# First-stage input prefetch: the next batch's input load and first layer norm move into the current batch's expert phase, with the load order and semaphore counts reworked

A Trainium2 kernel in raw Bass, reviewed for correctness before it was run.

## The reference

~~~python
import numpy as np
import jax
import jax.numpy as jnp
def _softmax(x, axis=-1):
    return jax.nn.softmax(x, axis=axis)
def _gelu(x):
    return jax.nn.gelu(x, approximate=True)
def _silu(x):
    return jax.nn.silu(x)
def _sigmoid(x):
    return jax.nn.sigmoid(x)
def _layernorm(x, axis=-1, eps=1e-05):
    m = jnp.mean(x, axis=axis, keepdims=True)
    v = jnp.var(x, axis=axis, keepdims=True)
    return (x - m) / jnp.sqrt(v + eps)
def _scatter_add(tgt, idx, src, axis=0):
    return tgt.at[idx].add(src)
def _segment_sum(src, seg, n):
    return jax.ops.segment_sum(src, seg, n)
kernel_name = 'mk_seq_preln_d2_jaxref_r8_ea971b'
def setup_inputs(seed: int=0):
    np.random.seed(seed)
    _w = jnp.asarray
    def _L0_attn_setup():
        import jax, jax.numpy as jnp
        import numpy as np
        HIDDEN = 256
        NUM_HEADS = 6
        HEAD_V = 64
        VALUE_DIM = NUM_HEADS * HEAD_V
        CONV_K = 4
        PHASE_BASE = 10000.0
        EPS = 1e-05
        def _causal_depthwise_conv(x, w):
            B, T, C = x.shape
            K = w.shape[1]
            xp = jnp.pad(x, ((0, 0), (K - 1, 0), (0, 0)))
            y = jnp.zeros_like(x)
            for j in range(K):
                y = y + xp[:, j:j + T, :] * w[:, j]
            return y
        def _rotate(x, ang):
            cos = jnp.cos(ang)
            sin = jnp.sin(ang)
            xe = x[..., ::2]
            xo = x[..., 1::2]
            ye = xe * cos - xo * sin
            yo = xo * cos + xe * sin
            return jnp.stack([ye, yo], axis=-1).reshape(x.shape)
        def _forward(hidden_states, Wq, Wk, Wv, Wa, Wb, Wg, Wo, conv_q, conv_k, conv_v, rms_w):
            B, T, _ = hidden_states.shape
            H, D = (NUM_HEADS, HEAD_V)
            inv_freq = 1.0 / PHASE_BASE ** (jnp.arange(0, D, 2, dtype=jnp.float32) / D)
            q = _causal_depthwise_conv(hidden_states @ Wq, conv_q).reshape(B, T, H, D)
            k = _causal_depthwise_conv(hidden_states @ Wk, conv_k).reshape(B, T, H, D)
            v = _causal_depthwise_conv(hidden_states @ Wv, conv_v).reshape(B, T, H, D)
            theta = q[..., ::2] * inv_freq
            psi = k[..., ::2] * inv_freq
            phi = theta - jnp.concatenate([jnp.zeros_like(theta[:, :1]), theta[:, :-1]], axis=1)
            alpha = jax.nn.sigmoid(hidden_states @ Wa)
            beta = jax.nn.sigmoid(hidden_states @ Wb)
            tm = lambda a: jnp.moveaxis(a, 1, 0)
            xs = (tm(theta), tm(psi), tm(phi), tm(v), tm(alpha), tm(beta))
            def step(state, inp):
                th, ps, ph, vt, at, bt = inp
                retained = _rotate(state, ph) * at[..., None]
                write = _rotate(vt, ps)
                new_state = retained + bt[..., None] * write
                out_t = _rotate(new_state, -th)
                return (new_state, out_t)
            state0 = jnp.zeros((B, H, D), hidden_states.dtype)
            _, out = jax.lax.scan(step, state0, xs)
            out = jnp.moveaxis(out, 0, 1)
            g = (hidden_states @ Wg).reshape(B, T, H, D)
            rms = jax.lax.rsqrt(jnp.mean(jnp.square(out), axis=-1, keepdims=True) + EPS)
            o = out * rms * rms_w * jax.nn.silu(g)
            return o.reshape(B, T, VALUE_DIM) @ Wo
        key = jax.random.key(seed)
        ks = jax.random.split(key, 12)
        s = 0.02
        return {'hidden_states': jax.random.normal(ks[0], (2, 256, HIDDEN), jnp.float32), 'Wq': jax.random.normal(ks[1], (HIDDEN, VALUE_DIM), jnp.float32) * s, 'Wk': jax.random.normal(ks[2], (HIDDEN, VALUE_DIM), jnp.float32) * s, 'Wv': jax.random.normal(ks[3], (HIDDEN, VALUE_DIM), jnp.float32) * s, 'Wa': jax.random.normal(ks[4], (HIDDEN, NUM_HEADS), jnp.float32) * s, 'Wb': jax.random.normal(ks[5], (HIDDEN, NUM_HEADS), jnp.float32) * s, 'Wg': jax.random.normal(ks[6], (HIDDEN, VALUE_DIM), jnp.float32) * s, 'Wo': jax.random.normal(ks[7], (VALUE_DIM, HIDDEN), jnp.float32) * s, 'conv_q': jax.random.normal(ks[8], (VALUE_DIM, CONV_K), jnp.float32) * s, 'conv_k': jax.random.normal(ks[9], (VALUE_DIM, CONV_K), jnp.float32) * s, 'conv_v': jax.random.normal(ks[10], (VALUE_DIM, CONV_K), jnp.float32) * s, 'rms_w': jnp.ones((HEAD_V,), jnp.float32)}
    _L0_attn_in = _L0_attn_setup()
    def _L0_ffn_setup():
        import jax, jax.numpy as jnp
        import numpy as np
        B, S, H = (4, 128, 256)
        E = 16
        K = 2
        I = 128
        N_SHARED = 2
        I_SHARED = I * N_SHARED
        RATIO = 0.1
        EPS = 1e-09
        def _swiglu(x, wg, wu, wd):
            return jax.nn.silu(x @ wg) * (x @ wu) @ wd
        key = jax.random.key(seed)
        ks = jax.random.split(key, 9)
        scale = 0.02
        x = jax.random.normal(ks[0], (B, S, H), dtype=jnp.float32)
        centroids = jax.random.normal(ks[1], (E, H), dtype=jnp.float32)
        gate_bias = jnp.zeros((E,), dtype=jnp.float32)
        wg_s = jax.random.normal(ks[2], (H, I_SHARED), dtype=jnp.float32) * scale
        wu_s = jax.random.normal(ks[3], (H, I_SHARED), dtype=jnp.float32) * scale
        wd_s = jax.random.normal(ks[4], (I_SHARED, H), dtype=jnp.float32) * scale
        wg = jax.random.normal(ks[5], (E, H, I), dtype=jnp.float32) * scale
        wu = jax.random.normal(ks[6], (E, H, I), dtype=jnp.float32) * scale
        wd = jax.random.normal(ks[7], (E, I, H), dtype=jnp.float32) * scale
        return {'x': x, 'centroids': centroids, 'gate_bias': gate_bias, 'wg_s': wg_s, 'wu_s': wu_s, 'wd_s': wd_s, 'wg': wg, 'wu': wu, 'wd': wd}
    _L0_ffn_in = _L0_ffn_setup()
    def _L1_attn_setup():
        import jax, jax.numpy as jnp
        import numpy as np
        key = jax.random.key(seed)
        ks = jax.random.split(key, 5)
        B, S, D = (1, 512, 256)
        H, Dh = (16, 128)
        scale = 1.0 / np.sqrt(D).astype(np.float32)
        return {'x': jax.random.normal(ks[0], (B, S, D), dtype=jnp.float32), 'W_K': jax.random.normal(ks[1], (H, Dh, D), dtype=jnp.float32) * scale, 'W_Q': jax.random.normal(ks[2], (H, Dh, D), dtype=jnp.float32) * scale, 'W_V': jax.random.normal(ks[3], (H, Dh, D), dtype=jnp.float32) * scale, 'W_O': jax.random.normal(ks[4], (D, H * Dh), dtype=jnp.float32) * scale}
    _L1_attn_in = _L1_attn_setup()
    def _L1_ffn_setup():
        import jax, jax.numpy as jnp
        import numpy as np
        HIDDEN = 256
        INTER = 688
        LUT_SIZE = 16
        def _ghost_linear(x, idx, lut):
            w = lut[idx]
            return jnp.einsum('bsh,oh->bso', x, w)
        key = jax.random.key(seed)
        k_x, k_lut, k_g, k_u, k_d = jax.random.split(key, 5)
        x = jax.random.normal(k_x, (2, 512, HIDDEN), dtype=jnp.float32)
        lut = jax.random.normal(k_lut, (LUT_SIZE,), dtype=jnp.float32) * 0.02
        gate_idx = jax.random.randint(k_g, (INTER, HIDDEN), 0, LUT_SIZE, dtype=jnp.int32)
        up_idx = jax.random.randint(k_u, (INTER, HIDDEN), 0, LUT_SIZE, dtype=jnp.int32)
        down_idx = jax.random.randint(k_d, (HIDDEN, INTER), 0, LUT_SIZE, dtype=jnp.int32)
        return {'x': x, 'lut': lut, 'gate_idx': gate_idx, 'up_idx': up_idx, 'down_idx': down_idx}
    _L1_ffn_in = _L1_ffn_setup()
    _d = {'L0_attn_hidden_states': _L0_attn_in['hidden_states'], 'L0_attn_Wq': _L0_attn_in['Wq'], 'L0_attn_Wk': _L0_attn_in['Wk'], 'L0_attn_Wv': _L0_attn_in['Wv'], 'L0_attn_Wa': _L0_attn_in['Wa'], 'L0_attn_Wb': _L0_attn_in['Wb'], 'L0_attn_Wg': _L0_attn_in['Wg'], 'L0_attn_Wo': _L0_attn_in['Wo'], 'L0_attn_conv_q': _L0_attn_in['conv_q'], 'L0_attn_conv_k': _L0_attn_in['conv_k'], 'L0_attn_conv_v': _L0_attn_in['conv_v'], 'L0_attn_rms_w': _L0_attn_in['rms_w'], 'L0_ffn_centroids': _L0_ffn_in['centroids'], 'L0_ffn_gate_bias': _L0_ffn_in['gate_bias'], 'L0_ffn_wg_s': _L0_ffn_in['wg_s'], 'L0_ffn_wu_s': _L0_ffn_in['wu_s'], 'L0_ffn_wd_s': _L0_ffn_in['wd_s'], 'L0_ffn_wg': _L0_ffn_in['wg'], 'L0_ffn_wu': _L0_ffn_in['wu'], 'L0_ffn_wd': _L0_ffn_in['wd'], 'L1_attn_W_K': _L1_attn_in['W_K'], 'L1_attn_W_Q': _L1_attn_in['W_Q'], 'L1_attn_W_V': _L1_attn_in['W_V'], 'L1_attn_W_O': _L1_attn_in['W_O'], 'L1_ffn_lut': _L1_ffn_in['lut'], 'L1_ffn_gate_idx': _L1_ffn_in['gate_idx'], 'L1_ffn_up_idx': _L1_ffn_in['up_idx'], 'L1_ffn_down_idx': _L1_ffn_in['down_idx']}
    _x0 = _d['L0_attn_hidden_states']
    _d['L0_attn_hidden_states'] = jax.random.normal(jax.random.fold_in(jax.random.key(seed), 1), (8, 512, 256), dtype=_x0.dtype)
    del _x0
    return _d
def reference(L0_attn_hidden_states, L0_attn_Wq, L0_attn_Wk, L0_attn_Wv, L0_attn_Wa, L0_attn_Wb, L0_attn_Wg, L0_attn_Wo, L0_attn_conv_q, L0_attn_conv_k, L0_attn_conv_v, L0_attn_rms_w, L0_ffn_centroids, L0_ffn_gate_bias, L0_ffn_wg_s, L0_ffn_wu_s, L0_ffn_wd_s, L0_ffn_wg, L0_ffn_wu, L0_ffn_wd, L1_attn_W_K, L1_attn_W_Q, L1_attn_W_V, L1_attn_W_O, L1_ffn_lut, L1_ffn_gate_idx, L1_ffn_up_idx, L1_ffn_down_idx):
    def _L0_attn_ref(hidden_states, Wq, Wk, Wv, Wa, Wb, Wg, Wo, conv_q, conv_k, conv_v, rms_w):
        import jax, jax.numpy as jnp
        import numpy as np
        HIDDEN = 256
        NUM_HEADS = 6
        HEAD_V = 64
        VALUE_DIM = NUM_HEADS * HEAD_V
        CONV_K = 4
        PHASE_BASE = 10000.0
        EPS = 1e-05
        def _causal_depthwise_conv(x, w):
            B, T, C = x.shape
            K = w.shape[1]
            xp = jnp.pad(x, ((0, 0), (K - 1, 0), (0, 0)))
            y = jnp.zeros_like(x)
            for j in range(K):
                y = y + xp[:, j:j + T, :] * w[:, j]
            return y
        def _rotate(x, ang):
            cos = jnp.cos(ang)
            sin = jnp.sin(ang)
            xe = x[..., ::2]
            xo = x[..., 1::2]
            ye = xe * cos - xo * sin
            yo = xo * cos + xe * sin
            return jnp.stack([ye, yo], axis=-1).reshape(x.shape)
        def _forward(hidden_states, Wq, Wk, Wv, Wa, Wb, Wg, Wo, conv_q, conv_k, conv_v, rms_w):
            B, T, _ = hidden_states.shape
            H, D = (NUM_HEADS, HEAD_V)
            inv_freq = 1.0 / PHASE_BASE ** (jnp.arange(0, D, 2, dtype=jnp.float32) / D)
            q = _causal_depthwise_conv(hidden_states @ Wq, conv_q).reshape(B, T, H, D)
            k = _causal_depthwise_conv(hidden_states @ Wk, conv_k).reshape(B, T, H, D)
            v = _causal_depthwise_conv(hidden_states @ Wv, conv_v).reshape(B, T, H, D)
            theta = q[..., ::2] * inv_freq
            psi = k[..., ::2] * inv_freq
            phi = theta - jnp.concatenate([jnp.zeros_like(theta[:, :1]), theta[:, :-1]], axis=1)
            alpha = jax.nn.sigmoid(hidden_states @ Wa)
            beta = jax.nn.sigmoid(hidden_states @ Wb)
            tm = lambda a: jnp.moveaxis(a, 1, 0)
            xs = (tm(theta), tm(psi), tm(phi), tm(v), tm(alpha), tm(beta))
            def step(state, inp):
                th, ps, ph, vt, at, bt = inp
                retained = _rotate(state, ph) * at[..., None]
                write = _rotate(vt, ps)
                new_state = retained + bt[..., None] * write
                out_t = _rotate(new_state, -th)
                return (new_state, out_t)
            state0 = jnp.zeros((B, H, D), hidden_states.dtype)
            _, out = jax.lax.scan(step, state0, xs)
            out = jnp.moveaxis(out, 0, 1)
            g = (hidden_states @ Wg).reshape(B, T, H, D)
            rms = jax.lax.rsqrt(jnp.mean(jnp.square(out), axis=-1, keepdims=True) + EPS)
            o = out * rms * rms_w * jax.nn.silu(g)
            return o.reshape(B, T, VALUE_DIM) @ Wo
        return _forward(hidden_states, Wq, Wk, Wv, Wa, Wb, Wg, Wo, conv_q, conv_k, conv_v, rms_w)
    def _L0_ffn_ref(x, centroids, gate_bias, wg_s, wu_s, wd_s, wg, wu, wd):
        import jax, jax.numpy as jnp
        import numpy as np
        B, S, H = (4, 128, 256)
        E = 16
        K = 2
        I = 128
        N_SHARED = 2
        I_SHARED = I * N_SHARED
        RATIO = 0.1
        EPS = 1e-09
        def _swiglu(x, wg, wu, wd):
            return jax.nn.silu(x @ wg) * (x @ wu) @ wd
        shared = _swiglu(x, wg_s, wu_s, wd_s) * RATIO
        affinity = jax.nn.sigmoid(jnp.einsum('bsh,eh->bse', x, centroids))
        biased = affinity + gate_bias
        _, top_idx = jax.lax.top_k(biased, K)
        top_aff = jnp.take_along_axis(affinity, top_idx, axis=-1)
        weights = top_aff / (top_aff.sum(-1, keepdims=True) + EPS)
        mask = (jax.nn.one_hot(top_idx, E, dtype=x.dtype) * weights[..., None]).sum(-2)
        routed = jnp.zeros_like(x)
        for e in range(E):
            routed = routed + mask[..., e:e + 1] * _swiglu(x, wg[e], wu[e], wd[e])
        return shared + routed
    def _L1_attn_ref(x, W_K, W_Q, W_V, W_O):
        import jax, jax.numpy as jnp
        import numpy as np
        b, pos, d_model = x.shape
        d_head = W_K.shape[1]
        k = jnp.einsum('ihd,bpd->biph', W_K, x)
        q = jnp.einsum('ihd,bpd->biph', W_Q, x)
        v = jnp.einsum('ihd,bpd->biph', W_V, x)
        scores = jnp.einsum('biph,biqh->biqp', k, q)
        mask = jnp.tril(jnp.ones((pos, pos), dtype=x.dtype))
        masked = scores * mask - jnp.float32(10000000000.0) * (1.0 - mask)
        attn = jax.nn.softmax(masked / jnp.sqrt(jnp.float32(d_head)), axis=-1)
        z = jnp.einsum('biqp,biph->biqh', attn, v)
        z_flat = jnp.transpose(z, (0, 2, 1, 3)).reshape(b, pos, -1)
        out = jnp.einsum('df,bqf->bqd', W_O, z_flat)
        return out
    def _L1_ffn_ref(x, lut, gate_idx, up_idx, down_idx):
        import jax, jax.numpy as jnp
        import numpy as np
        HIDDEN = 256
        INTER = 688
        LUT_SIZE = 16
        def _ghost_linear(x, idx, lut):
            w = lut[idx]
            return jnp.einsum('bsh,oh->bso', x, w)
        gate = _ghost_linear(x, gate_idx, lut)
        up = _ghost_linear(x, up_idx, lut)
        h = jax.nn.silu(gate) * up
        return _ghost_linear(h, down_idx, lut)
    x = L0_attn_hidden_states
    x = x + _L0_attn_ref(_layernorm(x, axis=-1), L0_attn_Wq, L0_attn_Wk, L0_attn_Wv, L0_attn_Wa, L0_attn_Wb, L0_attn_Wg, L0_attn_Wo, L0_attn_conv_q, L0_attn_conv_k, L0_attn_conv_v, L0_attn_rms_w)
    x = x + _L0_ffn_ref(_layernorm(x, axis=-1), L0_ffn_centroids, L0_ffn_gate_bias, L0_ffn_wg_s, L0_ffn_wu_s, L0_ffn_wd_s, L0_ffn_wg, L0_ffn_wu, L0_ffn_wd)
    x = x + _L1_attn_ref(_layernorm(x, axis=-1), L1_attn_W_K, L1_attn_W_Q, L1_attn_W_V, L1_attn_W_O)
    x = x + _L1_ffn_ref(_layernorm(x, axis=-1), L1_ffn_lut, L1_ffn_gate_idx, L1_ffn_up_idx, L1_ffn_down_idx)
    return x
_drawn_inputs = setup_inputs
def setup_inputs(seed=0):
    import zlib
    import numpy as np
    out = dict(_drawn_inputs(seed))
    spreads = {'L0_attn_rms_w': (1.0, 0.6), 'L0_ffn_gate_bias': (0.0, 0.732)}
    factors = {'L0_attn_Wq': 8.0,
     'L0_attn_Wk': 8.0,
     'L0_attn_Wa': 8.0,
     'L0_attn_Wb': 7.702,
     'L0_attn_conv_q': 8.0,
     'L0_attn_conv_k': 8.0,
     'L0_ffn_centroids': 7.125,
     'L0_ffn_wg_s': 8.0,
     'L0_ffn_wu_s': 8.0,
     'L0_ffn_wd_s': 8.0,
     'L0_ffn_wg': 5.984,
     'L0_ffn_wu': 5.907,
     'L0_ffn_wd': 5.932,
     'L1_ffn_lut': 3.786}
    for name, (base, spread) in spreads.items():
        noise = np.random.default_rng([zlib.crc32(name.encode()), seed]).standard_normal(out[name].shape)
        drawn = base * np.exp(spread * noise) if base else spread * noise
        out[name] = jnp.asarray(drawn.astype(out[name].dtype))
    for name, factor in factors.items():
        out[name] = (out[name] * factor).astype(out[name].dtype)
    return out
~~~

## The kernel before

This version passed the check below.

Parts that the change does not touch are left out, as marked.

~~~python
from contextlib import ExitStack
import math
import numpy as np
import concourse.bass as bass
from concourse import mybir
ALU = mybir.AluOpType
ACT = mybir.ActivationFunctionType
F32 = mybir.dt.float32
F32R = mybir.dt.float32r
BF16 = mybir.dt.bfloat16
I32 = mybir.dt.int32
AX_X = mybir.AxisListType.X
P = 128
NB, T, D = 8, 512, 256
NT = T // P
KD = D // P
HEADS0, PAIRS = 6, 32
HALF = HEADS0 * PAIRS // 2
TAPS = 4
EPS = 1e-5
NEXP, NSHARED = 16, 2
NE = NEXP + NSHARED
SHARED_RATIO = 0.1
NH, DH = 16, 128
NPAIR = NH // 2
QUADS = NH // 4 - 1
SCALE = 1.0 / math.sqrt(DH)
NEG = -1e10
INTER = 688
INTER_PAD = -(-INTER // P) * P
NM = INTER_PAD // P
LUTN = 16
FW = KD * INTER_PAD * 2 + NM * D
LC = FW // NB
TWO_PI = 2 * math.pi
ROUND = 1.5 * 2.0 ** 23
PI_HI = 6.28125
PI_LO = TWO_PI - PI_HI
PI_MAX = 3.1415925
RSQRT_SEED = float(0x5F3759DF)
START = 1
LUT_STEPS = 2
LN_LINKS = 14
L0_LINKS = 50
RC_LINKS = 19
def two_layer_program(nc, x_in, w0, wab, cw, invf, rmsw, wo0, cent, gbias, wexp, iota16, lutk, wpair, fidx, lut, out):
    ctx = ExitStack()
    with ctx:
        def sb(name, shape, dt=F32):
            return ctx.enter_context(nc.sbuf_tensor(name, shape, dt))
        def sem(name):
            return ctx.enter_context(nc.semaphore(name))
        x1 = nc.dram_tensor("x1_between_stages", [NB + 1, T, D], F32, kind="Internal").ap()
        bank = [ctx.enter_context(nc.psum_tensor(f"bank{i}", [P, 512], F32)) for i in range(8)]
# ... lines 55 to 68 left out
        def sb1(name, shape, dt=F32):
            return stage1.enter_context(nc.sbuf_tensor(name, shape, dt))
# ... lines 71 to 151 left out
        s_xn = [sem(f"ln{n}_normalised") for n in range(4)]
        s_hTp = [sem(f"ln{n}_transposed") for n in range(4)]
        s_hTa = [sem(f"ln{n}_copied_by_scalar") for n in range(4)]
        s_hTv = [sem(f"ln{n}_copied_by_vector") for n in range(4)]
        s_lnc = [sem(f"ln{n}_chain") for n in range(4)]
        s_xdone = [sem(f"sublayer{n}_added") for n in range(4)]
        s_pv = sem("l0_projected_for_vector")
        s_pa = sem("l0_projected_for_scalar")
# ... lines 160 to 178 left out
        s_rc = sem("router_chain")
        s_w = [sem(f"expert_gate_up_weights{i}") for i in range(2)]
        s_wd = [sem(f"expert_down_weights{i}") for i in range(2)]
        s_wgh = sem("expert_gate_up_weights_high")
        s_wgl = sem("expert_gate_up_weights_split")
        s_wdh = sem("expert_down_weights_high")
        s_wdl = sem("expert_down_weights_split")
        s_mh = sem("moe_input_high")
        s_ml = sem("moe_input_split")
        s_ah = sem("expert_activation_high")
        s_al = sem("expert_activation_split")
        s_gu = sem("expert_gate_product")
        s_up = sem("expert_up_product")
        s_silu = sem("expert_silu")
        s_act = sem("expert_activation")
        s_dn = sem("expert_down_product")
        s_acc = sem("expert_added")
        s_facc = sem("ffn_weights_moved")
        s_fidx = sem("ffn_indices_loaded")
        s_lut = sem("lut_chain")
# ... lines 199 to 225 left out
        s_o = sem("out_product_bank")
        s_ob = sem("out_product_added")
        s_ri = sem("row_sum_inverted")
        s_fwh = sem("ffn_weights_high")
# ... lines 230 to 237 left out
        CONST_DMAS = 11
        block = ctx.enter_context(nc.Block())
        def rows(ap):
            return ap.rearrange("(n p) d -> p n d", p=P)
        SCORE_BANKS = ((0, 2), (1,), (3,))
        PROB_TILES = ((0,), (1, 3), (2,))
        PROB_COLS = (4 * P, 4 * P, 2 * P)
        def score(i):
            if i == 0:
                return bank[2][:, 3 * P:4 * P]
            return bank[{2: 2, 1: 3, 3: 4}[i]][:, 0:(i + 1) * P]
        def prob_at(j):
            return ((0, 0), (1, 0), (2, 0), (1, 3 * P))[j]
        @block.sync
        def _(sp):
            for dst, src in ((w0s, w0), (wabs, wab), (cws, cw), (invfs, invf), (rmsws, rmsw), (wo0s, wo0),
                             (cents, cent), (gbiass, gbias), (iotas, iota16), (lutks, lutk), (luts, lut)):
                sp.dma_start(dst[:], src).then_inc(s_const, 16)
            sp.dma_start(x1[NB, :, :], x_in[0, :, :]).then_inc(s_pad, 16)
            with sp.Fori(0, NB) as b:
                sp.wait_ge(s_x0free, b + START)
                sp.dma_start(xin[:], rows(x_in[bass.ds(b, 1), :, :].rearrange("a t d -> (a t) d"))).then_inc(s_x0, 16)
                indices = fidx[bass.ds(b, 1), :, :].rearrange("a p n -> (a p) n")
                sp.wait_ge(s_lut, LUT_STEPS * LUTN * b + START)
                sp.dma_start(fidxs[:], indices).then_inc(s_fidx, 16)
                with sp.Fori(0, NE // 2) as i:
                    for p in range(2):
                        w = wexp[bass.ds(2 * i + p, 1), :, :].rearrange("a p n -> (a p) n")
                        gate_up_w, down_w = w[:, 0:2 * D], w[:, 2 * D:]
                        sp.wait_ge(s_wgl, b * NE + 2 * i + (p - 1 + 2 * START))
                        sp.dma_start(wgu[p][:], gate_up_w).then_inc(s_w[p], 16)
                        sp.wait_ge(s_wdl, b * NE + 2 * i + (p - 1 + 2 * START))
                        sp.dma_start(wdn[p][:], down_w).then_inc(s_wd[p], 16)
            sp.wait_ge(s_st1, 16 * NB)
            sp.wait_ge(s_pad, 16)
            def pair_weights(p, w):
                return ((s_wr[p], wraw[p][:, 0:4 * D], w[:, 0:4 * D]),
                        (s_wrv[p], wraw[p][:, 4 * D:6 * D], w[:, 4 * D:6 * D]),
                        (s_wro[p], wraw_o[p][:].rearrange("p h d -> p (h d)"), w[:, 6 * D:]))
            def reload_pair(n, p, w):
                qk, v_, o = pair_weights(p, w)
                sp.wait_ge(s_wq, 2 * n - 2)
                sp.dma_start(qk[1], qk[2]).then_inc(qk[0], 16)
                sp.wait_ge(s_wv, n - 1)
                sp.dma_start(v_[1], v_[2]).then_inc(v_[0], 16)
                sp.wait_ge(s_wo, 2 * n - 2)
                sp.dma_start(o[1], o[2]).then_inc(o[0], 16)
            sp.dma_start(xin[:], rows(x1[0, :, :])).then_inc(s_x1, 16)
            for p in range(2):
                for loaded, dst, src in pair_weights(p, wpair[p]):
                    sp.dma_start(dst, src).then_inc(loaded, 16)
            with sp.Fori(0, NB) as b:
                next_x = rows(x1[bass.ds(b + 1, 1), :, :].rearrange("a t d -> (a t) d"))
                sp.wait_ge(s_x1free, b + 1)
                sp.dma_start(xin[:], next_x).then_inc(s_x1, 16)
                with sp.Fori(1, NPAIR // 2) as i:
                    for p in range(2):
                        reload_pair(b * NPAIR + 2 * i + p, p,
                                    wpair[bass.ds(2 * i + p, 1), :, :].rearrange("a p n -> (a p) n"))
                for p in range(2):
                    reload_pair(b * NPAIR + (NPAIR + p), p, wpair[p])
            for p in range(2):
                for loaded in (s_wr, s_wrv, s_wro):
                    sp.wait_ge(loaded[p], 16 * (NB * NPAIR // 2 + 1))
        @block.gpsimd
        def _(pool):
            for s, n in ((s_kept1, 1), (s_wgl, 2), (s_wdl, 2)):
                pool.sem_inc(s, n * START)
            pool.memset(ident[:], 0.0).then_inc(s_made, 1)
# ... lines 307 to 322 left out
            pool.wait_ge(s_const, 16 * CONST_DMAS)
            with pool.Fori(0, NB) as b:
                def low_gate_up(e, p):
                    pool.wait_ge(s_wgh, b * NE + e + 1)
                    pool.tensor_tensor(wgu2[p][1][:], wgu[p][:], wgu2[p][0][:].bitcast(F32), ALU.subtract
                                       ).then_inc(s_wgl, 1)
                def low_down(e, p):
                    pool.wait_ge(s_wdh, b * NE + e + 1)
                    pool.tensor_tensor(wdn2[p][1][:], wdn[p][:], wdn2[p][0][:].bitcast(F32), ALU.subtract
                                       ).then_inc(s_wdl, 1)
                low_gate_up(0, 0)
                low_gate_up(1, 1)
                low_down(0, 0)
                pool.wait_ge(s_fidx, (b + 1) * 16)
                for e in range(LUTN):
                    n = LUT_STEPS * (b * LUTN + e) + START
                    if e == 0:
                        pool.wait_ge(s_facc, b + START)
                    pool.wait_ge(s_lut, n)
                    pool.tensor_tensor(gate_op[:], ident[:, 0:1], ident[:, 0:1], ALU.subtract)
# ... lines 343 to 350 left out
                for k in range(KD):
                    pool.wait_ge(s_mh, b * KD + k + 1)
                    pool.tensor_tensor(hm2[1][:, k, :], hT[:, k, :], hm2[0][:, k, :].bitcast(F32), ALU.subtract
                                       ).then_inc(s_ml, 1)
                low_down(1, 1)
                low_gate_up(2, 0)
                with pool.Fori(0, NE // 2 - 2) as i:
                    for c in range(2):
                        low_gate_up(2 * i + (c + 3), (c + 1) % 2)
# ... lines 360 to 362 left out
                low_down(NE - 1, 1)
                pool.wait_ge(s_acc, (b + 1) * NE + START)
                pool.dma_start(rows(x1[bass.ds(b, 1), :, :].rearrange("a t d -> (a t) d")), xr[:]).then_inc(s_st1, 16)
                pool.wait_ge(s_st1, b * 16 + 16)
                pool.sem_inc(s_kept1, 1)
# ... lines 368 to 392 left out
        def _(sc):
# ... lines 394 to 397 left out
            def layer_norm_copy(n, b):
                sc.wait_ge(s_hTp[n], b + 1)
                sc.activation(hT[:, 0, :], bank[0][:], ACT.Copy).then_inc(s_hTa[n], 1)
            with sc.Fori(0, NB) as b:
                def high_gate_up(e, p, nload):
                    sc.wait_ge(s_w[p], nload * 16)
                    sc.wait_ge(s_up, b * NE + e - 1 + 2 * START)
                    high(wgu2[p][0][:], wgu[p][:], s_wgh)
                def high_down(e, p, nload):
                    sc.wait_ge(s_wd[p], nload * 16)
                    sc.wait_ge(s_dn, b * NE + e - 1 + 2 * START)
                    high(wdn2[p][0][:], wdn[p][:], s_wdh)
# ... lines 410 to 442 left out
                def silu_expert(e, p):
                    sc.wait_ge(s_gu, b * NE + e + 1)
                    sc.wait_ge(s_act, b * NE + e - 1 + 2 * START)
                    sc.activation(sg[p][:], bank[p][:], ACT.Silu).then_inc(s_silu, 1)
                def high_act(e, p):
                    sc.wait_ge(s_act, b * NE + e + 1 + 2 * START)
                    sc.wait_ge(s_dn, b * NE + e - 1 + 2 * START)
                    high(act2[p][0][:], act[p][:], s_ah)
# ... lines 451 to 469 left out
            def layer_norm_high(n, b, dst, bank0):
                sc.wait_ge(s_hTp[n], b + 1)
                for k in range(KD):
                    high(dst[0][:, k, :], bank[bank0 + k][:], s_hTa[n])
# ... lines 474 to 504 left out
            open_batch(0)
            sc.wait_ge(s_facc, NB + START)
            high(fw2[0][:], fws[:], s_fwh)
            with sc.Fori(0, NB) as b:
                def softmax(g):
                    for n, tiles in enumerate(SCORE_BANKS):
# ... lines 511 to 522 left out
                def head(i, j, last_pair=False, last=False):
# ... lines 524 to 539 left out
                    high_z(g)
                with sc.Fori(0, QUADS) as i:
                    for j in range(4):
                        head(i, j)
# ... lines 544 to 546 left out
                layer_norm_high(3, b, f2, 3)
                def silu(m):
                    sc.wait_ge(s_fg, b * NM + m + 1)
                    if m >= 2:
                        sc.wait_ge(s_fm, b * NM + m - 1)
                    sc.activation(fsg[m % 2][:], bank[m % 2][:], ACT.Silu).then_inc(s_fs, 1)
                silu(0)
                for m in range(NM):
                    if m + 1 < NM:
                        silu(m + 1)
                    sc.wait_ge(s_fm, b * NM + m + 1)
                    high(fa2[0][:, m, :], ft[m % 2][:], s_fh)
                sc.wait_ge(s_xdone[3], b + 1 + START)
                sc.dma_start(rows(out[bass.ds(b, 1), :, :].rearrange("a t d -> (a t) d")), xr[:]).then_inc(s_st2, 16)
            sc.wait_ge(s_st2, 16 * NB + 16)
        @block.vector
        def _(ve_):
            v = ve_
            for s, n in ((s_x0free, 1), (s_acc, 1), (s_ob, 1), (s_xdone[3], 1), (s_act, 2), (s_al, 2), (s_facc, 1)):
                v.sem_inc(s, n * START)
            v.wait_ge(s_const, 16 * CONST_DMAS)
            v.memset(mask[:], SHARED_RATIO).then_inc(s_setup, 1)
            for k in range(KD):
                for j in range(2):
                    v.tensor_copy(wabr[:, k, j].rearrange("p h (a c) -> p (h a) c", c=PAIRS),
                                  wabs[:, k, j, :].unsqueeze(2).to_broadcast([P, HEADS0, PAIRS]))
            v.tensor_scalar(cws[:, 0], cws[:, 0], invfs[:, 0:1], -1.0, ALU.mult, ALU.mult)
            v.tensor_scalar(cws[:, 1], cws[:, 1], invfs[:, 0:1], None, ALU.mult).then_inc(s_setup, 1)
            v.wait_ge(s_setup, 2)
            def rsqrt(n, link, extra):
                link(v.tensor_scalar(ry[:, 0:n].bitcast(I32), va[:, 0:n].bitcast(I32), -0.5, RSQRT_SEED,
                                     ALU.mult, ALU.add))
                for _ in range(3):
                    link(v.tensor_tensor(rt[:, 0:n], ry[:, 0:n], ry[:, 0:n], ALU.mult))
                    link(v.scalar_tensor_tensor(rt[:, 0:n], rt[:, 0:n], -0.5, va[:, 0:n], ALU.mult, ALU.mult))
                    link(v.scalar_tensor_tensor(ry[:, 0:n], rt[:, 0:n], 1.5, ry[:, 0:n], ALU.add, ALU.mult))
            def layer_norm(n, b, src):
# ... lines 584 to 588 left out
                for i in range(NT):
                    ins = v.bn_stats(stats[:, i, :], src[:, i, :])
                link(ins)
                v.tensor_tensor(mv[:, :, 0], stats[:, :, 1], stats[:, :, 4], ALU.add)
                v.tensor_tensor(rt[:, 0:NT], stats[:, :, 1], stats[:, :, 4], ALU.subtract)
                link(v.tensor_tensor(mv[:, :, 1], stats[:, :, 2], stats[:, :, 5], ALU.add))
                v.tensor_scalar(mv[:, :, 0], mv[:, :, 0], 0.5, None, ALU.mult)
                v.tensor_scalar(mv[:, :, 1], mv[:, :, 1], 1.0 / D, EPS, ALU.mult, ALU.add)
                link(v.tensor_tensor(rt[:, 0:NT], rt[:, 0:NT], rt[:, 0:NT], ALU.mult))
                link(v.scalar_tensor_tensor(va[:, 0:NT], rt[:, 0:NT], 0.25, mv[:, :, 1], ALU.mult, ALU.add))
                rsqrt(NT, link, 0)
                assert done[0] == LN_LINKS
                if n == 3:
                    v.wait_ge(s_hTp[2], b + 2)
                for i in range(NT):
                    ins = v.tensor_scalar(xn[:, i, :], src[:, i, :], mv[:, i, 0:1], ry[:, i:i + 1],
                                          ALU.subtract, ALU.mult)
                ins.then_inc(s_xn[n], 1)
                if n < 2:
                    v.wait_ge(s_hTp[n], b + 1)
                    v.tensor_copy(hT[:, 1, :], bank[1][:]).then_inc(s_hTv[n], 1)
            def layer_norm_low(n, b, dst, bank0):
                for k in range(KD):
                    v.wait_ge(s_hTa[n], b * KD + k + 1)
                    low(dst, bank[bank0 + k][:], s_hTv[n], lambda part: part[:, k, :])
            def low(parts, src, done, at=lambda part: part[:], scale=None):
                high_ = at(parts[0]).bitcast(F32)
                if scale is None:
                    v.tensor_tensor(at(parts[1]), src, high_, ALU.subtract).then_inc(done, 1)
                else:
                    v.scalar_tensor_tensor(at(parts[1]), src, scale, high_, ALU.mult, ALU.subtract).then_inc(done, 1)
            with v.Fori(0, NB) as b:
                v.wait_ge(s_x0, (b + 1) * 16)
                layer_norm(0, b, xin)
                done = [0]
                def link(ins):
                    done[0] += 1
                    ins.then_inc(s_l0, 1)
                    v.wait_ge(s_l0, b * L0_LINKS + done[0])
                def conv_tile(n, dst, hf, quant, first):
                    v.wait_ge(s_pv, b * 8 + n + 1)
                    src = bank[n % 4][0:HALF, :]
                    tap = [cws[:, quant, hf, j:j + 1] for j in range(TAPS)]
                    d = dst[:, hf, :]
                    if first:
                        link(v.tensor_scalar(d, src, tap[TAPS - 1], None, ALU.mult))
                    else:
                        link(v.scalar_tensor_tensor(d, src, tap[TAPS - 1], d, ALU.mult, ALU.add))
                    for s in range(1, TAPS):
                        ins = v.scalar_tensor_tensor(d[:, s:T], src[:, 0:T - s], tap[TAPS - 1 - s], d[:, s:T],
                                                     ALU.mult, ALU.add)
                        if s < TAPS - 1:
# ... lines 641 to 643 left out
                for hf in range(2):
# ... lines 645 to 647 left out
                    link(v.tensor_scalar(n_, a, 1.0 / TWO_PI, ROUND, ALU.mult, ALU.add))
                    link(v.tensor_scalar(n_, n_, ROUND, None, ALU.subtract))
                    link(v.scalar_tensor_tensor(a, n_, -PI_HI, a, ALU.mult, ALU.add))
                    link(v.scalar_tensor_tensor(a, n_, -PI_LO, a, ALU.mult, ALU.add))
# ... lines 652 to 654 left out
                for hf in range(2):
                    v.wait_ge(s_trig, b * 2 + hf + 1)
                    v.wait_ge(s_ab, b * 4 + 2 * hf + 2)
                    h = (slice(None), hf, slice(None))
                    v.tensor_tensor(cs[h], cs[h], be[h], ALU.mult)
                    link(v.tensor_tensor(sn[h], sn[h], be[h], ALU.mult))
# ... lines 661 to 670 left out
                for hf in range(2):
                    h = (slice(None), hf, slice(None))
                    v.scalar_tensor_tensor(ge[h], ge[h], rmsws[:, 0:1], oe[h], ALU.mult, ALU.mult)
                    ins = v.scalar_tensor_tensor(go[h], go[h], rmsws[:, 1:2], oo[h], ALU.mult, ALU.mult)
                link(ins)
                v.wait_ge(s_ms, b + 1)
                link(v.tensor_scalar(va[:], bank[2][:, 0:NT * HEADS0], 1.0 / (2 * PAIRS), EPS, ALU.mult, ALU.add))
                rsqrt(NT * HEADS0, link, 0)
                v.tensor_copy(rexp[:].rearrange("p t h c -> p (t h) c"),
                              ry[:].unsqueeze(2).to_broadcast([P, NT * HEADS0, PAIRS])).then_inc(s_re, 1)
                v.wait_ge(s_rT, b + 1)
                for hf in range(2):
                    h = (slice(None), hf, slice(None))
                    v.tensor_tensor(ge[h], ge[h], bank[4 + hf][0:HALF, :], ALU.mult)
                    ins = v.tensor_tensor(go[h], go[h], bank[4 + hf][0:HALF, :], ALU.mult)
                ins.then_inc(s_y, 1)
                assert done[0] == L0_LINKS, done[0]
                v.wait_ge(s_o0, b + 1)
                v.wait_ge(s_kept1, b + START)
                for i in range(2):
                    ins = v.tensor_tensor(xr[:, 2 * i:2 * i + 2, :].rearrange("p n d -> p (n d)"), bank[6 + i][:],
                                          xin[:, 2 * i:2 * i + 2, :].rearrange("p n d -> p (n d)"), ALU.add)
                ins.then_inc(s_x0free, 1)
                v.wait_ge(s_x0free, b + 1 + START)
                layer_norm(1, b, xr)
                rdone = [0]
                def rlink(ins):
                    rdone[0] += 1
                    ins.then_inc(s_rc, 1)
                    v.wait_ge(s_rc, b * RC_LINKS + rdone[0])
                v.wait_ge(s_lg, b + 1)
                v.tensor_scalar(bia[:], bank[2][:, 0:NT * NEXP].rearrange("p (t e) -> p t e", t=NT), -87.0, None,
                                ALU.max).then_inc(s_lgc, 1)
                v.wait_ge(s_ex, b + 1)
                rlink(v.tensor_scalar(r1[:], aff[:], 1.0, None, ALU.add))
                rlink(v.reciprocal(aff[:], r1[:]))
                rlink(v.tensor_tensor(bia[:], aff[:], gbiass[:], ALU.add))
                for turn in range(2):
                    rlink(v.tensor_reduce(m1[:], bia[:], AX_X, ALU.max))
                    rlink(v.tensor_tensor(r1[:], bia[:], m1[:].unsqueeze(2).to_broadcast([P, NT, NEXP]), ALU.is_lt))
                    rlink(v.scalar_tensor_tensor(r1[:].rearrange("p t e -> p (t e)"),
                                                 r1[:].rearrange("p t e -> p (t e)"), float(NE),
                                                 iotas[:].rearrange("p t e -> p (t e)"), ALU.mult, ALU.add))
                    rlink(v.tensor_reduce(m1[:], r1[:], AX_X, ALU.min))
# ... lines 715 to 723 left out
                rlink(v.tensor_reduce(m1[:], pick[:], AX_X, ALU.add))
                rlink(v.tensor_scalar(m1[:], m1[:], 1e-9, None, ALU.add))
                rlink(v.reciprocal(m1[:], m1[:]))
                assert rdone[0] == RC_LINKS, rdone[0]
# ... lines 728 to 730 left out
                def activate(g, p):
                    v.wait_ge(s_silu, g + 1)
                    v.wait_ge(s_up, g + 1 + 2 * START)
                    v.wait_ge(s_al, g - 1 + 2 * START)
                    v.tensor_tensor(act[p][:], sg[p][:], bank[2 + p][:], ALU.mult).then_inc(s_act, 1)
                    v.wait_ge(s_ah, g + 1)
                    low(act2[p], act[p][:], s_al)
                def accumulate(g, e, p):
                    v.wait_ge(s_dn, g + 1 + 2 * START)
                    v.wait_ge(s_acc, g + START)
                    for i in range(NT):
                        ins = v.scalar_tensor_tensor(xr[:, i, :], bank[4 + 2 * p + i // 2][:, (i % 2) * D:(i % 2 + 1) * D],
                                                     mask[:, i, bass.ds(e, 1)], xr[:, i, :], ALU.mult, ALU.add)
                    ins.then_inc(s_acc, 1)
                activate(b * NE, 0)
                with v.Fori(0, NE - 2, 2) as e:
                    for p in range(2):
                        g = b * NE + e + p
                        activate(g + 1, 1 - p)
                        accumulate(g, e + p, p)
                activate(b * NE + NE - 1, 1)
                accumulate(b * NE + NE - 2, NE - 2, 0)
                accumulate(b * NE + NE - 1, NE - 1, 1)
                v.wait_ge(s_lut, LUT_STEPS * LUTN * (b + 1) + START)
                v.tensor_scalar(fws[:, bass.ds(b * LC, LC)], facc[:], 1.0, None, ALU.mult).then_inc(s_facc, 1)
            def low_qk(g):
                v.wait_ge(s_qh, g + 1)
                low(q2, bank[0][:], s_ql, scale=SCALE)
                v.wait_ge(s_kh, g + 1)
                low(k2, bank[1][:], s_kl)
            def low_v(c, r, half, src):
                v.wait_ge(s_vh, c + 1)
                low(v2[r], src, s_vl, lambda part: part[:, 2 * half:2 * half + 2].rearrange("p t h n -> p (t h n)"))
            def open_batch(b):
                low_qk(b * NH)
                low_v(b * NH, 0, 0, bank[5][:])
                low_v(b * NH + 1, 0, 1, bank[2][:])
            v.wait_ge(s_st1, 16 * NB)
            v.wait_ge(s_facc, NB + START)
            v.wait_ge(s_x1, 16)
            layer_norm(2, 0, xin)
            layer_norm_low(2, 0, h2, 0)
            open_batch(0)
            v.wait_ge(s_fwh, 1)
            low(fw2, fws[:], s_fw)
            with v.Fori(0, NB) as b:
                def score_max(g):
                    for n, tiles in enumerate(SCORE_BANKS):
# ... lines 779 to 789 left out
                def invert_sums(g):
                    v.wait_ge(s_ob, g + START)
                    v.reciprocal(rinv[:], rsum[:]).then_inc(s_ri, 1)
                def add_out(g):
                    v.wait_ge(s_ri, g + 1)
                    v.wait_ge(s_x1free, b + 1)
                    v.wait_ge(s_ob, g + START)
                    for n in range(2):
                        v.wait_ge(s_o, 2 * g + n + 1 + 3 * START)
                        for i in (2 * n, 2 * n + 1):
                            ins = v.scalar_tensor_tensor(xr[:, i, :], bank[6 + n][:, (i % 2) * D:(i % 2 + 1) * D],
                                                         rinv[:, i:i + 1], xr[:, i, :], ALU.mult, ALU.add)
                    ins.then_inc(s_ob, 1)
                def head(i, j, first=False, last_pair=False, last=False):
                    g = b * NH + (4 * i + j)
# ... lines 805 to 815 left out
                v.wait_ge(s_st2, b * 16 + 16)
                v.tensor_copy(xr[:], xin[:]).then_inc(s_x1free, 1)
                with v.Fori(0, QUADS) as i:
                    for j in (1, 2, 3, 4):
                        head(i + j // 4, j % 4)
                head(QUADS, 1)
                v.wait_ge(s_x1, (b + 2) * 16)
                layer_norm(2, b + 1, xin)
                head(QUADS, 2, last_pair=True)
                head(QUADS, 3, last_pair=True, last=True)
                add_out(b * NH + NH - 1)
                layer_norm_low(2, b + 1, h2, 0)
                v.wait_ge(s_ob, b * NH + NH + START)
                layer_norm(3, b, xr)
                open_batch(b + 1)
                layer_norm_low(3, b, f2, 3)
# ... lines 832 to 846 left out
                for i in range(2):
                    x2 = xr[:, 2 * i:2 * i + 2, :].rearrange("p n d -> p (n d)")
                    ins = v.tensor_tensor(x2, bank[6 + i][:], x2, ALU.add)
                ins.then_inc(s_xdone[3], 1)
        @block.tensor
        def _(pe):
# ... lines 853 to 864 left out
            def layer_norm_transpose(n, b, bank0=0):
                pe.wait_ge(s_xn[n], b + 1)
                for k in range(KD):
                    for i in range(NT):
                        ins = pe.transpose(bank[bank0 + k][:, i * P:(i + 1) * P], xn[:, i, k * P:(k + 1) * P],
                                           ident[:])
                ins.then_inc(s_hTp[n], 1)
                pe.wait_ge(s_hTa[n], (b + 1) * (1 if n < 2 else KD))
                pe.wait_ge(s_hTv[n], (b + 1) * (1 if n < 2 else KD))
            def project3(dst, w_at, x):
                for k in range(KD):
# ... lines 876 to 882 left out
            with pe.Fori(0, NB) as b:
# ... lines 884 to 927 left out
                def gate_up(g, p, first=False):
                    pe.wait_ge(s_wgl, g + 1 + 2 * START)
                    if first:
                        pe.wait_ge(s_lgc, b + 1)
# ... lines 932 to 935 left out
                    if not first:
                        pe.wait_ge(s_act, g - 1 + 2 * START)
                    project3(bank[2 + p][:], lambda part, k: wgu2[p][part][:, D + k * P:D + (k + 1) * P], hm2
                             ).then_inc(s_up, 1)
                def down(g, p):
                    pe.wait_ge(s_wdl, g + 1 + 2 * START)
                    pe.wait_ge(s_al, g + 1 + 2 * START)
                    for i in range(NT):
                        ins = mm3(bank[4 + 2 * p + i // 2][:, (i % 2) * D:(i % 2 + 1) * D],
# ... lines 945 to 950 left out
                with pe.Fori(0, NE // 2 - 1) as i:
                    for p in (1, 0):
                        g = b * NE + 2 * i + (2 - p)
                        gate_up(g + 1, 1 - p)
                        pe.wait_ge(s_acc, g - 1 + START)
                        down(g, p)
                pe.wait_ge(s_acc, b * NE + NE - 2 + START)
                down(b * NE + NE - 1, 1)
            def make_qk(g, e):
# ... lines 960 to 981 left out
            with pe.Fori(0, NB) as b:
# ... lines 983 to 1012 left out
                def project_out(g, e):
                    pe.wait_ge(s_wo, g + 1)
                    pe.wait_ge(s_zl, g + 1)
                    pe.wait_ge(s_ob, g + START)
                    for n in range(2):
                        for i in (2 * n, 2 * n + 1):
# ... lines 1019 to 1022 left out
                def head(i, j, first=False, last_pair=False, last=False):
# ... lines 1024 to 1032 left out
                    if first:
                        pe.wait_ge(s_xdone[3], b + START)
                    if not last:
                        pe.wait_ge(s_ql, g + 2)
# ... lines 1037 to 1040 left out
                head(0, 0, first=True)
                with pe.Fori(0, QUADS) as i:
                    for j in (1, 2, 3, 4):
                        head(i + j // 4, j % 4)
# ... lines 1045 to 1063 left out
                pe.wait_ge(s_fa, b * NM + NM)
                pe.wait_ge(s_ob, b * NH + NH + START)
                for i in range(NT):
                    for m in range(NM):
# ... lines 1068 to 1071 left out
_OUT = (NB, T, D)
def kernel(**inputs):
    import concourse.bacc as bacc
    from concourse.bass_utils import run_bass_kernel_spmd
    a = {k: np.asarray(v) for k, v in inputs.items()}
    def halves(w, parity):
        return w[..., parity::2].reshape(*w.shape[:-1], 2, HALF)
    def kt(w):
        return w.reshape(KD, P, -1).transpose(1, 0, 2)
    wq, wk, wv, wg = (a["L0_attn_W" + c] for c in "qkvg")
    w0 = np.stack([halves(wq, 0), halves(wk, 0), halves(wv, 0), halves(wv, 1), halves(wg, 0), halves(wg, 1)], 1)
    w0 = kt(w0.reshape(D, -1)).reshape(P, KD, 6, 2, HALF)
    wab = kt(np.concatenate([a["L0_attn_Wa"], a["L0_attn_Wb"]], 1)).reshape(P, KD, 2, HEADS0)
    cq, ck, cv = (a["L0_attn_conv_" + c].T for c in "qkv")
    cw = np.stack([halves(cq, 0), halves(ck, 0), halves(cv, 0), halves(cv, 1)])
    cw = cw.transpose(3, 0, 2, 1)
    invf = np.tile((1.0 / 10000.0 ** (np.arange(0, 64, 2, dtype=np.float32) / np.float32(64))).astype(np.float32), 3)
    rw = np.tile(a["L0_attn_rms_w"].reshape(PAIRS, 2), (3, 1))
    wo0 = a["L0_attn_Wo"].reshape(2, HALF, 2, D).transpose(1, 0, 2, 3)
    cent = kt(a["L0_ffn_centroids"].T)
    gb = np.tile(a["L0_ffn_gate_bias"], (P, NT, 1))
    gate = np.concatenate([a["L0_ffn_wg"], a["L0_ffn_wg_s"].reshape(D, NSHARED, P).transpose(1, 0, 2)])
    up = np.concatenate([a["L0_ffn_wu"], a["L0_ffn_wu_s"].reshape(D, NSHARED, P).transpose(1, 0, 2)])
    down = np.concatenate([a["L0_ffn_wd"], a["L0_ffn_wd_s"].reshape(NSHARED, P, D)])
    def ekt(w):
        return w.reshape(NE, KD, P, P).transpose(0, 2, 1, 3).reshape(NE, P, D)
    wexp = np.concatenate([ekt(gate), ekt(up), down], 2)
    iota = np.tile(np.arange(NEXP, dtype=np.float32), (P, NT, 1))
    lutk = np.tile(np.arange(NE, dtype=np.float32), (P, 1))
    wq1, wk1, wv1 = (a["L1_attn_W_" + c] for c in "QKV")
    qk = np.stack([wq1, wk1], 1).reshape(NPAIR, 2, 2, DH, KD, P).transpose(0, 5, 1, 2, 4, 3).reshape(NPAIR, P, -1)
    vw = wv1.reshape(NPAIR, 2, DH, KD, P).transpose(0, 4, 3, 1, 2).reshape(NPAIR, P, -1)
    ow = a["L1_attn_W_O"].reshape(D, NPAIR, 2, DH).transpose(1, 3, 2, 0).reshape(NPAIR, P, -1)
    wpair = np.concatenate([qk, vw, ow], 2)
    gi, ui, di = (a[f"L1_ffn_{n}_idx"] for n in ("gate", "up", "down"))
    def padded(idx):
        return np.concatenate([idx, np.full((INTER_PAD - INTER, D), LUTN, idx.dtype)])
    fidx = np.concatenate([kt(padded(gi).T).reshape(P, -1), kt(padded(ui).T).reshape(P, -1),
                           padded(di.T).reshape(NM, P, D).transpose(1, 0, 2).reshape(P, -1)], 1)
    fidx = fidx.reshape(P, NB, LC).transpose(1, 0, 2)
    lut = np.zeros((P, NE), np.float32)
    lut[:, :LUTN] = a["L1_ffn_lut"]
    named = dict(x=a["L0_attn_hidden_states"], w0=w0, wab=wab, cw=cw, invf=invf[:, None], rmsw=rw, wo0=wo0, cent=cent,
                 gbias=gb, wexp=wexp, iota=iota, lutk=lutk, wpair=wpair, fidx=fidx, lut=lut)
    nc = bacc.Bacc("TRN2", target_bir_lowering=False, num_devices=1)
    arrays, args = {}, []
    for name, arr in named.items():
        arr = np.ascontiguousarray(arr)
        arrays[f"in_{name}"] = arr
        args.append(nc.dram_tensor(f"in_{name}", arr.shape, mybir.dt.from_np(arr.dtype), kind="ExternalInput").ap())
    args.append(nc.dram_tensor("out_x", _OUT, F32, kind="ExternalOutput").ap())
    two_layer_program(nc, *args)
    r = run_bass_kernel_spmd(nc, [arrays], core_ids=[0])
    return r.results[0]["out_x"]
~~~

## The change

The change takes the input load and the first layer norm of a batch off the critical path of the first stage. The sync engine loads `x_in[b + 1]` into `xin` as soon as the attention residual of batch b has read the old contents. The vector engine normalises that input between the last `activate` and the last two `accumulate` calls. The tensor engine can then start the next batch's transposes while the last expert results are still being added. A ninth input row, a copy of the first, keeps the last trip's prefetch in bounds.

~~~diff
--- before.py
+++ after.py
@@ -253,22 +253,27 @@
             for dst, src in ((w0s, w0), (wabs, wab), (cws, cw), (invfs, invf), (rmsws, rmsw), (wo0s, wo0),
                              (cents, cent), (gbiass, gbias), (iotas, iota16), (lutks, lutk), (luts, lut)):
                 sp.dma_start(dst[:], src).then_inc(s_const, 16)
             sp.dma_start(x1[NB, :, :], x_in[0, :, :]).then_inc(s_pad, 16)
+            def load_experts(b, i):
+                for p in range(2):
+                    w = wexp[bass.ds(2 * i + p, 1), :, :].rearrange("a p n -> (a p) n")
+                    gate_up_w, down_w = w[:, 0:2 * D], w[:, 2 * D:]
+                    sp.wait_ge(s_wgl, b * NE + 2 * i + (p - 1 + 2 * START))
+                    sp.dma_start(wgu[p][:], gate_up_w).then_inc(s_w[p], 16)
+                    sp.wait_ge(s_wdl, b * NE + 2 * i + (p - 1 + 2 * START))
+                    sp.dma_start(wdn[p][:], down_w).then_inc(s_wd[p], 16)
+            sp.dma_start(xin[:], rows(x_in[0, :, :])).then_inc(s_x0, 16)
             with sp.Fori(0, NB) as b:
-                sp.wait_ge(s_x0free, b + START)
-                sp.dma_start(xin[:], rows(x_in[bass.ds(b, 1), :, :].rearrange("a t d -> (a t) d"))).then_inc(s_x0, 16)
                 indices = fidx[bass.ds(b, 1), :, :].rearrange("a p n -> (a p) n")
                 sp.wait_ge(s_lut, LUT_STEPS * LUTN * b + START)
                 sp.dma_start(fidxs[:], indices).then_inc(s_fidx, 16)
-                with sp.Fori(0, NE // 2) as i:
-                    for p in range(2):
-                        w = wexp[bass.ds(2 * i + p, 1), :, :].rearrange("a p n -> (a p) n")
-                        gate_up_w, down_w = w[:, 0:2 * D], w[:, 2 * D:]
-                        sp.wait_ge(s_wgl, b * NE + 2 * i + (p - 1 + 2 * START))
-                        sp.dma_start(wgu[p][:], gate_up_w).then_inc(s_w[p], 16)
-                        sp.wait_ge(s_wdl, b * NE + 2 * i + (p - 1 + 2 * START))
-                        sp.dma_start(wdn[p][:], down_w).then_inc(s_wd[p], 16)
+                load_experts(b, 0)
+                next_x = rows(x_in[bass.ds(b + 1, 1), :, :].rearrange("a t d -> (a t) d"))
+                sp.wait_ge(s_x0free, b + 1)
+                sp.dma_start(xin[:], next_x).then_inc(s_x0, 16)
+                with sp.Fori(1, NE // 2) as i:
+                    load_experts(b, i)
             sp.wait_ge(s_st1, 16 * NB)
             sp.wait_ge(s_pad, 16)
             def pair_weights(p, w):
                 return ((s_wr[p], wraw[p][:, 0:4 * D], w[:, 0:4 * D]),
@@ -561,9 +566,9 @@
             sc.wait_ge(s_st2, 16 * NB + 16)
         @block.vector
         def _(ve_):
             v = ve_
-            for s, n in ((s_x0free, 1), (s_acc, 1), (s_ob, 1), (s_xdone[3], 1), (s_act, 2), (s_al, 2), (s_facc, 1)):
+            for s, n in ((s_acc, 1), (s_ob, 1), (s_xdone[3], 1), (s_act, 2), (s_al, 2), (s_facc, 1)):
                 v.sem_inc(s, n * START)
             v.wait_ge(s_const, 16 * CONST_DMAS)
             v.memset(mask[:], SHARED_RATIO).then_inc(s_setup, 1)
             for k in range(KD):
@@ -603,11 +608,11 @@
                 for i in range(NT):
                     ins = v.tensor_scalar(xn[:, i, :], src[:, i, :], mv[:, i, 0:1], ry[:, i:i + 1],
                                           ALU.subtract, ALU.mult)
                 ins.then_inc(s_xn[n], 1)
-                if n < 2:
-                    v.wait_ge(s_hTp[n], b + 1)
-                    v.tensor_copy(hT[:, 1, :], bank[1][:]).then_inc(s_hTv[n], 1)
+            def layer_norm_copied(n, b):
+                v.wait_ge(s_hTp[n], b + 1)
+                v.tensor_copy(hT[:, 1, :], bank[1][:]).then_inc(s_hTv[n], 1)
             def layer_norm_low(n, b, dst, bank0):
                 for k in range(KD):
                     v.wait_ge(s_hTa[n], b * KD + k + 1)
                     low(dst, bank[bank0 + k][:], s_hTv[n], lambda part: part[:, k, :])
@@ -616,11 +621,12 @@
                 if scale is None:
                     v.tensor_tensor(at(parts[1]), src, high_, ALU.subtract).then_inc(done, 1)
                 else:
                     v.scalar_tensor_tensor(at(parts[1]), src, scale, high_, ALU.mult, ALU.subtract).then_inc(done, 1)
+            v.wait_ge(s_x0, 16)
+            layer_norm(0, 0, xin)
             with v.Fori(0, NB) as b:
-                v.wait_ge(s_x0, (b + 1) * 16)
-                layer_norm(0, b, xin)
+                layer_norm_copied(0, b)
                 done = [0]
                 def link(ins):
                     done[0] += 1
                     ins.then_inc(s_l0, 1)
@@ -690,10 +696,11 @@
                 for i in range(2):
                     ins = v.tensor_tensor(xr[:, 2 * i:2 * i + 2, :].rearrange("p n d -> p (n d)"), bank[6 + i][:],
                                           xin[:, 2 * i:2 * i + 2, :].rearrange("p n d -> p (n d)"), ALU.add)
                 ins.then_inc(s_x0free, 1)
-                v.wait_ge(s_x0free, b + 1 + START)
+                v.wait_ge(s_x0free, b + 1)
                 layer_norm(1, b, xr)
+                layer_norm_copied(1, b)
                 rdone = [0]
                 def rlink(ins):
                     rdone[0] += 1
                     ins.then_inc(s_rc, 1)
@@ -748,8 +755,10 @@
                         g = b * NE + e + p
                         activate(g + 1, 1 - p)
                         accumulate(g, e + p, p)
                 activate(b * NE + NE - 1, 1)
+                v.wait_ge(s_x0, (b + 2) * 16)
+                layer_norm(0, b + 1, xin)
                 accumulate(b * NE + NE - 2, NE - 2, 0)
                 accumulate(b * NE + NE - 1, NE - 1, 1)
                 v.wait_ge(s_lut, LUT_STEPS * LUTN * (b + 1) + START)
                 v.tensor_scalar(fws[:, bass.ds(b * LC, LC)], facc[:], 1.0, None, ALU.mult).then_inc(s_facc, 1)
@@ -1110,9 +1119,10 @@
                            padded(di.T).reshape(NM, P, D).transpose(1, 0, 2).reshape(P, -1)], 1)
     fidx = fidx.reshape(P, NB, LC).transpose(1, 0, 2)
     lut = np.zeros((P, NE), np.float32)
     lut[:, :LUTN] = a["L1_ffn_lut"]
-    named = dict(x=a["L0_attn_hidden_states"], w0=w0, wab=wab, cw=cw, invf=invf[:, None], rmsw=rw, wo0=wo0, cent=cent,
+    x = a["L0_attn_hidden_states"]
+    named = dict(x=np.concatenate([x, x[:1]]), w0=w0, wab=wab, cw=cw, invf=invf[:, None], rmsw=rw, wo0=wo0, cent=cent,
                  gbias=gb, wexp=wexp, iota=iota, lutk=lutk, wpair=wpair, fidx=fidx, lut=lut)
     nc = bacc.Bacc("TRN2", target_bir_lowering=False, num_devices=1)
     arrays, args = {}, []
     for name, arr in named.items():
~~~

## The check

The check is the build for the chip, then a run in the instruction-level simulator with its race detector on. The run must end, and the outputs must be finite and agree with the reference within bounds. The ways it can end:

A. it passes
B. a data race: two accesses to the same memory (SBUF, PSUM or DRAM) that nothing orders, a PSUM bank conflict among them
C. a semaphore race: a wait that different increments can meet, or an increment or clear that is not ordered with a wait and can change what the wait sees
D. deadlock or hang: instructions wait on each other for ever, whether the build finds the cycle, the simulator stops, or the run times out
E. NaN or inf turns up in an output or on the way
F. wrong values: finite, but they differ from the reference by more than the check allows
G. a read of memory that was never written or still holds another tile's data, or an access out of bounds
H. the build refuses the kernel: no space, an operand or instruction that the hardware rules do not allow, or a check of the builder such as low-precision accumulation
I. the chip stops the program with an error

## The review, before the run

**Early release of the tensor engine (riskiest).** `s_xn[0]` used to rise after all of the previous batch's vector work. It now rises before `accumulate(NE-2)` and `accumulate(NE-1)`, which still read banks 4 to 7.
- The tensor engine can therefore run `layer_norm_transpose(0, b+1)` early, writing banks 0 and 1.
- The last readers of those banks are `silu_expert(NE-2)` and `silu_expert(NE-1)` on the scalar engine. `activate(b * NE + NE - 1, 1)` waits `s_silu >= b*NE + NE` before the norm starts, so both reads are finished.
- Banks 2 and 3 are read by `activate` itself, also earlier.
- After the transposes the tensor engine stops at `pe.wait_ge(s_hTv[n], ...)`. That increment now comes from `layer_norm_copied(0, b)` at the top of the next vector trip, after both accumulates. No projection can reach banks 4 to 7 early.

**`xn`.** The early norm overwrites `xn`. Its last reader is the transpose for norm 1 of the same batch, and `layer_norm_copied(1, b)` waited `s_hTp[1] >= b+1`. Norm 1 of the next batch rewrites `xn` after `layer_norm_copied(0, b+1)` has waited `s_hTp[0]`. The last trip's extra norm has no tensor-engine reader. Stage 2 rewrites `xn` on the same engine after its wait on `s_st1`, which follows the last `s_acc` and so the extra norm.

**`hT`.** The scalar engine may now write `hT[:, 0, :]` while the accumulates run. The pool's and scalar's reads of `hT` feed `hm2`, which the expert matmuls consume before the tensor engine can raise `s_hTp[0]` again.

**`xin`.** The load of row b+1 waits `s_x0free >= b+1`, raised by the last residual add. In-order vector completion covers the norm reads before it. Stage 2's first load of `xin` waits `s_st1`, which follows the last `s_acc`. That increment follows the extra norm in vector order, so neither the read nor the previous load is still open.

**`s_x0` counts.** One load before the loop and eight inside give 144. The waits are 16 before the loop, then `(b + 2) * 16` = 32 to 144. Load b+1 needs `s_x0free` b+1, reached only after the vector engine consumed the earlier count. Two loads never share the semaphore in flight, a case the Trainium skill's "DMA: Bandwidth & Descriptors" warns about.

**`s_x0free` counts.** The initial increment is gone, and both visible waits changed to `b + 1`. The value after batch b is b+1.

**`s_lnc[0]` and `s_xn[0]`.** The calls use batch numbers 0, then 1 to 8, each once, so the `LN_LINKS` chain stays contiguous. The tensor engine's wait for b+1 was passed long before b+2 is signalled.

**Deadlock on the sync queue.** The sync engine now blocks on `s_x0free` with only expert pair 0 loaded.
- `high_gate_up(2, 0)` needs `s_up >= b*NE + 3`, which is the up product of expert 0 in this batch. That lies after norm 1, so attention cannot depend on pair 1.
- The pool's work before the LUT needs `wgu[0]`, `wgu[1]` and `wdn[0]`, all in `load_experts(b, 0)`.
- `load_experts(b, 0)` itself needs at most `b*NE + 2` on `s_wgl` and `s_wdl`, the totals after the previous batch.
- The tail's wait on `s_x0` is met by a load queued ahead of experts 2 to 31.

**Scratch.** In the visible code `stats`, `mv`, `rt`, `va` and `ry` are touched only by the vector engine. Norm 1 and the attention chain are finished with them by the tail. `accumulate` uses none of them.

**Shapes and build.** `np.concatenate([x, x[:1]])` gives nine rows, and the largest index is 8. `bass.ds` with a plain integer start is already used in `accumulate(..., NE - 2, 0)`. `Fori(1, ...)` and `ds(b + 1, 1)` already appear in stage 2.

**Numerics.** The arithmetic per batch is unchanged, and the extra row is finite.

**Least trusted.** The early `s_xn[0]` increment deserves the least trust, together with the omitted lines. Another user of `s_x0free`, or a buffer sharing memory with `xn`, would matter. Nothing shown suggests either.

A 88%, B 5%, C 1%, D 3%, E 0.3%, F 1%, G 0.7%, H 0.7%, I 0.3%.

Forecast: A

## The result

The version passed the check.

## Which parts matter

Each of these was run through the same check:

- the change without its part at lines 263 to 270 (from `with sp.Fori(0, NE // 2) as i:`) of the kernel before: deadlocked ("DeadlockException: Deadlock detected! / simulate(): machine quiescent with 26 timeline(s) still parked — deadlock: /   core 0 I-2069: parked on SemWait { wait: SyncWait { sync_type: semaphore, id: 106, ant_name: Some("x_loaded_stage1"), wait_mode: sem_ge_reg, wait_value: None, wait_reg: Some("DVE_tmp_2066") }, receive_overhead_ns: 7 }")

## Why

**The prefetch is the only later supply of `s_x0`.** The change issues one load before the loop and one per trip, so the count goes from 16 to 144. The vector engine waits for 16, then for `(b + 2) * 16`, which runs from 32 to 144.

The run without the part at the expert loop shows that this pairing is needed. It keeps the old `sp.Fori(0, NE // 2)` and loses the in-loop load, so the count stays at 16.

In code order, the vector engine on trip 0 passes `activate(b * NE + NE - 1, 1)` and reaches `v.wait_ge(s_x0, (b + 2) * 16)`, which asks for 32. No sync-engine line after the pre-loop load raises that semaphore again, so this is a missing increment. The message fits: a wait on "x_loaded_stage1" with a register value named for DVE. That this name belongs to `s_x0` is read from its use, since the definition is left out.

**The load cannot overwrite `xin` early.** It waits `s_x0free >= b + 1`. With the initial increment gone, in the visible code that value comes only from the residual add of batch b, the last reader of the old row. The three edits belong together:
- Had the increment stayed, trip 0's wait would pass at once and row 1 could land under the first norm.
- Had the vector engine kept `b + 1 + START`, it would wait for a count that only its own next trip raises.

Neither was run.

**The sync engine blocks without starving attention.** `load_experts(b, 0)` runs first and needs at most `b * NE + 2` on `s_wgl` and `s_wdl`, the totals after the previous batch. It supplies every expert weight that the pool's visible work needs before `low_gate_up(2, 0)`. `high_gate_up(2, 0)` needs `s_up >= b * NE + 3`, the up product of this batch's expert 0, which follows norm 1. So pair 1 is not needed before `s_x0free` rises.

**The early `s_xn[0]` touches only free banks.** The tensor engine ends each trip with `down(b * NE + NE - 1, 1)`, which waits `s_al` up to this batch's last `activate`. That `activate` waited `s_silu`, so the scalar engine's reads of banks 0 and 1 are over before the next transposes write them. The two remaining `accumulate` calls read banks 4 to 7.

The tensor engine then stops at `pe.wait_ge(s_hTv[n], ...)`. That is raised by `layer_norm_copied(0, b)` at the top of the next vector trip, after both accumulates.

**Splitting out the copy avoids a hang.** Suppose the copy were still inside `layer_norm`. On the last trip the vector engine would wait for a ninth `s_hTp[0]`, after which come its last accumulates. The tensor engine makes eight such transposes in the first stage and then leaves the loop, so the wait could not be met (not run).

**The ends of the range.** Trip 7 reads row 8, which exists because of `np.concatenate([x, x[:1]])`. Stage 2's first load of `xin` waits for all of `s_st1`. The last store follows the last `s_acc`, and that follows the extra norm in vector order.

**Not settled.** Only one part was removed, and that run shows the load must exist, not that its position is the only workable one. By the visible counts, a load after the whole expert loop would also end, only later (not run). Whether the load could precede `load_experts(b, 0)` depends on left-out scalar lines. The ordering of the pool's last `hT` reads against the next batch's copy also rests partly on left-out lines and on the passing run.

## On a chip

The pass does not show whether the prefetch shortens the kernel on a chip, or whether its timing there exposes an ordering the simulator did not test; no chip run is shown. By the Trainium skill's "PSUM — Partial Sum Buffer", two engines in one bank and quadrant at once raise an error on hardware. The early transposes therefore depend on the bank separation and the waits read from the code.

## The review in hindsight

The forecast was right. The deciding steps were the `s_x0` count ("One load before the loop and eight inside give 144") and the deadlock check on the sync queue. The latter found that the tail's wait "is met by a load queued ahead of experts 2 to 31". The queue order is right but the range is not: `NE` is 18, so the loop after the load covers experts 2 to 17. The run without that part confirms that the wait hangs when the load is missing.

There are also two omissions, and neither affects the verdict. The review's argument for banks 0 and 1, from where the norm sits after the last `activate`, holds. A stronger guard is the tensor engine's own final `down`, which waits `s_al` and holds wherever the norm is placed. It also noted that the last trip's extra norm has no tensor-engine reader, but did not connect this to the split of `layer_norm_copied`. With the copy left inside, that missing transpose would leave the vector engine waiting for ever (not run).

## What to carry to other kernels

When a load moves from the top of a loop trip to a prefetch for the next trip, recount from zero both the load's semaphore and the one that frees its buffer. The pre-loop load, the in-loop load, the removed initial increment and each wait's offset must change together; here, dropping the in-loop load left the consumer parked at the first tail wait. Then check the last trip: an extra prefetched step must not wait for another engine that has already left the loop, and its index must stay in bounds. Finally, check that a queue blocking on the new wait has already issued everything that the awaited work needs.
